# A change to a kernel

A Trainium2 kernel in raw Bass. Each change is traced through the code before it is run; then its result is given, and at the end why.

## The inputs

From the reference program:

~~~python
kernel_name = 'mk_flamingo_gated_d1_seqx_r8_996d9e'
~~~

The reference program's inputs, by name, type and shape:

~~~text
x: float32 [64, 128, 128]
ctx_768: float32 [64, 120, 96]
g_xattn: float32 [1]
g_ffn: float32 [1]
L0_xattn_Wq: float32 [128, 128]
L0_xattn_bq: float32 [128]
L0_xattn_Wk: float32 [96, 128]
L0_xattn_bk: float32 [128]
L0_xattn_Wv: float32 [96, 128]
L0_xattn_bv: float32 [128]
L0_xattn_Wo: float32 [128, 128]
L0_xattn_bo: float32 [128]
L0_ffn_n1_w: float32 [128]
L0_ffn_n2_w: float32 [128]
L0_ffn_wq: float32 [128, 128]
L0_ffn_wk: float32 [128, 128]
L0_ffn_wv: float32 [128, 128]
L0_ffn_wo: float32 [128, 128]
L0_ffn_qn_w: float32 [8]
L0_ffn_kn_w: float32 [8]
L0_ffn_gate_w: float32 [4, 128]
L0_ffn_e0_up: float32 [256, 128]
L0_ffn_e0_down: float32 [128, 256]
L0_ffn_e1_w1: float32 [256, 128]
L0_ffn_e1_w2: float32 [256, 128]
L0_ffn_e1_down: float32 [128, 256]
L0_ffn_e2_l1: float32 [256, 128]
L0_ffn_e2_l2: float32 [256, 256]
L0_ffn_e2_l3: float32 [256, 256]
L0_ffn_e2_l4: float32 [128, 256]
L0_ffn_e3_down: float32 [128, 128]
L0_ffn_e3_up: float32 [256, 128]
L0_ffn_e3_out: float32 [128, 256]
~~~

## The kernel

This version passes the check below. Parts that the changes do not touch are left out, as marked.

~~~python
from contextlib import ExitStack
import numpy as np
import concourse.bass as bass
from concourse import mybir
F32 = mybir.dt.float32
BF16 = mybir.dt.bfloat16
F32R = mybir.dt.float32r
ALU = mybir.AluOpType
ACT = mybir.ActivationFunctionType
AX = mybir.AxisListType
P = 128
SEQS = 64
KV = 120
DC = 96
H = 16
HD = 8
E = 4
HID = 256
KEEP = 32
UP = P - KEEP
G = 4
NG = SEQS // G
TOK = G * P
CT = G * KV
HT = 4
NT = H // HT
HALF = G // 2
VW = HD + 1
SPLIT = 3
HIGH_LOW = {"q": (0, 1, 0), "k": (0, 0, 1)}
LN_EPS = 1e-5
RMS_EPS = 1.1920929e-07
SCALE = float(HD) ** -0.5
MASKED = -1e30
F32_MAX = float(np.finfo(np.float32).max)
WCOLS = [("Wq", P), ("Wk", P), ("Wv", P), ("Wo", P), ("wqk", 2 * P), ("wv", P), ("wo", UP), ("gate", P),
# ... lines 37 to 39 left out
VCOLS = ["bq", "bk", "n1", "n2", "qn", "kn", "gx", "gf"]
ROWS = ["bv", "bo"]
M_FILLS = [("e1_w1", 0), ("e1_w2", 0), ("e1_w1", 1), ("e1_w2", 1), ("e2_l1", 0), ("e2_l1", 1), ("e0_up", 0), ("e0_up", 1),
           ("down", 1), ("e2_l2", 0), ("e2_l2", 1), ("down", 0), ("e3_down", 0), ("e2_l3", 0), ("e2_l3", 1),
           ("e3_up", 0), ("e3_up", 1), ("down", 2), ("down", 3)]
HID_AT = {"e1": 0, "e2_l1": 2, "e0_up": 4, "e2_l2": 0, "e3_down": 4, "e2_l3": 2, "e3_up": 0}
DOWN_OF = {0: "e0_up", 1: "e1", 2: "e2_l3", 3: "e3_up"}
RINGS = {"s1": ["s1a", "s1b"], "s2": ["s2a", "s2b"], "x": ["xa", "xb"], "pv": ["pv"], "t": ["t"]}
BANKS = [b for ring in RINGS.values() for b in ring]
def first_scores():
    tiles = {p: [(p, "s1", (b, c), "s1") for b in range(G) for c in range(NT)] for p in "AB"}
    fills = [("M", "fill", f, "x") for f in M_FILLS]
    between = {
        0: [("M", "squares", 0, None), ("B", "copy", 0, None)],
        1: [("M", "norm", 0, None), ("B", "norm", 0, None)],
        2: [("A", "base", 0, None), ("M", "xfT", 0, "x"), ("B", "hT", 0, "x"), ("A", "v", 0, "x")],
        3: [("M", "logits", 0, "x")],
        4: [("B", "qk", b, "x") for b in range(G)],
        5: [fills.pop(0), fills.pop(0)] + [("B", "squares", 0, None)],
        6: [fills.pop(0), fills.pop(0)] + [("B", "roots", 0, None)],
        7: [("B", "v", 0, "x"), fills.pop(0)],
        8: [("M", "gates", 0, None), fills.pop(0)],
        9: [("B", "scale", 0, None), ("B", "qT", 0, "x"), ("B", "kT", 0, "x")],
    }
    for i in range(10, len(tiles["A"])):
        between[i] = [fills.pop(0)]
    s = []
    for i, tile in enumerate(tiles["A"]):
        s += [tile] + between[i]
    s += [("A", "mT", 0, "x"), fills.pop(0)]
    left = len(fills)
    for i, tile in enumerate(tiles["B"]):
        s.append(tile)
        while fills and len(fills) > left * (len(tiles["B"]) - 3 - i) / (len(tiles["B"]) - 2):
            s.append(fills.pop(0))
    return s + fills + [("M", "store", 0, None), ("B", "mT", 0, "x")]
def second_scores():
    tiles = [(p, b, c) for half in range(G // HALF) for p in "AB" for b in range(half * HALF, (half + 1) * HALF) for c in range(NT)]
    later = {1: [("N", "load", 0, None), ("N", "norm", 0, None)], 6: [("N", "xT", 0, "x")], 9: [("N", "q", 0, "x")],
             11: [("N", "k", 0, "x")]}
    for i, (p, b, c) in enumerate(tiles):
        later.setdefault(i + 2, []).append((p, "pv", (b, c), "pv" if c == NT - 1 else None))
        if c == NT - 1:
            later.setdefault(i + 3, []).append((p, "oT", b, "t"))
            later.setdefault(i + 4, []).append((p, "nT", b, "x"))
            later.setdefault(i + 5, []).append((p, "wo", b, "x"))
            if p == "A" and b == G - 1:
                later.setdefault(i + 6, []).append(("A", "stats", 0, None))
    s = []
    for i in range(len(tiles) + 6):
        if i < len(tiles):
            p, b, c = tiles[i]
            s.append((p, "s2", (b, c), "s2"))
            if (p, b, c) == ("A", G - 1, NT - 1):
                s.append(("N", "stacks", 0, None))
        s += later.get(i, [])
    return s + [("B", "out", 0, None)]
def schedule_of_a_step():
    return first_scores() + second_scores()
SCHEDULE = schedule_of_a_step()
def bank_of_each_use():
    at, out = dict.fromkeys(RINGS, 0), {}
    for part, work, index, ring in SCHEDULE:
        if ring:
            out[part, work, index] = RINGS[ring][at[ring] % len(RINGS[ring])]
            at[ring] += 1
    return out
BANK = bank_of_each_use()
def uses_before(parts, key=None):
    n = dict.fromkeys(BANKS, 0)
    for part, work, index, ring in SCHEDULE:
        if (part, work, index) == key:
            break
        if ring and part in parts:
            n[BANK[part, work, index]] += 1
    return n
PARTS = "NABM"
RAMP = [(-1, "N"), (0, "NA"), (1, "NAB")]
LOOP = (2, NG - 1)
TAIL = [(NG - 1, "ABM"), (NG, "BM"), (NG + 1, "M")]
# ... lines 120 to 123 left out
        self.before = {k: uses_before(parts, k)[BANK[k]] for k in self.works if k in BANK}
        full = uses_before(PARTS)
        self.base = dict.fromkeys(BANKS, 0)
# ... lines 127 to 137 left out
    def group(self, part):
        return self.t + 1 - PARTS.index(part)
    def first(self, part):
        return self.parts != PARTS and self.group(part) == 0
    def fills(self, *key):
        return self.base[BANK[key]] + self.before[key] + 1
    def drains(self, sources, fill=None):
        uses = {}
        for key in sources:
            uses[BANK[key]] = max(uses.get(BANK[key], 0), self.before[key] + 1)
        if fill is not None:
            uses[BANK[fill]] = max(uses.get(BANK[fill], 0), self.before[fill])
        pairs = [(bank, self.base[bank] + n) for bank, n in uses.items()]
        return [(bank, n) for bank, n in pairs if not isinstance(n, int) or n > 0]
def run_steps(engine, step):
    for t, parts in RAMP:
        step(Step(t, parts))
    with engine.Fori(*LOOP) as t:
        step(Step(t, PARTS))
    for t, parts in TAIL:
        step(Step(t, parts))
def build(nc, x, ctxT, weights, vcols, rows, out):
    ctx = ExitStack()
    with ctx:
        def sb(name, shape, dt=F32):
            return ctx.enter_context(nc.sbuf_tensor(name, shape, dt))
        def sem(name):
            return ctx.enter_context(nc.semaphore(name))
        psum = {b: ctx.enter_context(nc.psum_tensor(f"ps_{b}", [P, 512], F32)) for b in BANKS}
        filled = {b: sem(f"filled_{b}") for b in BANKS}
        drained = {b: sem(f"drained_{b}") for b in BANKS}
        W = sb("W", [P, sum(n for _, n in WCOLS)])
        at, w = 0, {}
# ... lines 171 to 183 left out
        identb = sb("identb", [P, P], BF16)
        neg_half = sb("neg_half", [P, G])
        rms_eps = sb("rms_eps", [P, G])
        one = sb("one", [P, 1])
        lower = sb("lower", [P, E * E])
        above = sb("above", [P, 1, P], BF16)
        pick = {"A": sb("pickA", [P, KV], BF16), "B": sb("pickB", [P, P], BF16)}
        xt, xn, x1, xy, x2, ym = (sb(n, [P, G, P]) for n in ("xt", "xn", "x1", "xy", "x2", "ym"))
        hb = xn
        ctT = sb("ctT", [DC, CT])
        xnT, xfT = (sb(n, [P, TOK]) for n in ("xnT", "xfT"))
        hT = xnT
        keys = {"A": KV, "B": P}
        whole = sb("whole", [P, TOK])
        xf = whole[:].rearrange("p (b d) -> p b d", b=G)
        split = {o: sb("split_" + o, [P, 2, TOK], F32R) for o in "qk"}
        scratch = {p + o: nc.dram_tensor(f"scratch_{p}{o}", [P * SPLIT, TOK], F32, kind="Internal").ap() for p in "AB" for o in "qk"}
        qTb = {p: sb("qTb" + p, [P, TOK], BF16) for p in "AB"}
        kTb = {p: sb("kTb" + p, [P, G * keys[p]], BF16) for p in "AB"}
        qd = {p: sb("qd" + p, [P, NT, HT, TOK], F32R) for p in "AB"}
        kst = {p: sb("kst" + p, [P, NT, G * keys[p]], F32R) for p in "AB"}
        kd = {p: sb("kd" + p, [P, H, G * keys[p]], BF16) for p in "AB"}
        mr = {p: sb("mr" + p, [P, H, HALF, P], BF16) for p in "AB"}
        V = {p: sb("V" + p, [P, G, H, VW]) for p in "AB"}
        mpad = {p: sb("mpad" + p, [P, P]) for p in "AB"}
        mneg = {p: mpad[p][:, 0:G * H].rearrange("p (a h b) -> p a h b", a=G // HALF, h=H) for p in "AB"}
        mTb = {p: sb("mTb" + p, [G * H, P], BF16) for p in "AB"}
        qk = sb("qk", [P, G, 2 * P])
        rden = sb("rden", [P, H])
        on = sb("on", [P, P])
        onT = sb("onT", [P, P])
        hid = sb("hid", [P, 6, TOK])
        sq = hid[:, 2:4].rearrange("p a (b d) -> p (a b) d", d=2 * P)
        sqM = hid[:, 2].rearrange("p (b d) -> p b d", b=G)
        probs = hid[:, 0:4]
        th, tu = hid[:, 5], hid[:, 4]
        oT = hid[:, 4]
        stA, stB = sb("stA", [P, G, 6]), sb("stB", [P, G, 6])
        mvA, mvB = sb("mvA", [P, G, 2]), sb("mvB", [P, G, 2])
        veA, veB = sb("veA", [P, G]), sb("veB", [P, G])
        rsA = sb("rsA", [P, G])
        rB = sb("rB", [P, 6, G])
        hs, hr = sb("hs", [P, 2 * H * G]), sb("hr", [P, 2 * H * G])
# ... lines 227 to 230 left out
        gates = sb("gates", [P, G, E])
# ... lines 232 to 236 left out
        stacks_loaded = {p: sem("stacks_loaded" + p) for p in "AB"}
        m_loaded = {p: sem("m_loaded" + p) for p in "AB"}
        cast_ready = {p: sem("cast_ready" + p) for p in "AB"}
        split_ready = {o: sem("split_ready_" + o) for o in "qk"}
        split_stored = {o: sem("split_stored_" + o) for o in "qk"}
        a_stats, a_rstd, xn_ready, x1_base = (sem(n) for n in ("a_stats", "a_rstd", "xn_ready", "x1_base"))
        x1_copied, b_stats, b_pow, b_rs, hb_ready = (sem(n) for n in ("x1_copied", "b_stats", "b_pow", "b_rs", "hb_ready"))
        sq_ready, hs_ready, root_ready, hr_ready, qk_ready = (sem(n) for n in ("sq_ready", "hs_ready", "root_ready", "hr_ready", "qk_ready"))
        y_ready = sem("y_ready")
        m_sq, m_ms, m_r, xf_ready, y_copied = (sem(n) for n in ("m_sq", "m_ms", "m_r", "xf_ready", "y_copied"))
        gate_step, gate_exp, silu_tanh = (sem(n) for n in ("gate_step", "gate_exp", "silu_tanh"))
        rden_ready = sem("rden_ready")
        GROUP_KD, GROUP_STACKS, USE_STORED = 16 * H, 16 * 2 * HT, 16 * SPLIT
        def uses_of_split(st, part):
            g = st.group(part)
            if part == "M":
                return 2 * g + 4 if not isinstance(g, int) else 2 * NG if g == NG - 1 else min(2 * g + 4, 2 * NG - 1)
            if part == "N":
                return 0 if st.first("N") else 2 * g - 1
            return min(2 * g + 2, 2 * NG - 1) if isinstance(g, int) else 2 * g + 2
        SETUP_DVE, SETUP_POOL, SETUP_ACT = 1, 1, 1
        GATE_STEPS = 16
        block = ctx.enter_context(nc.Block())
        @block.sync
        def _(sp):
# ... lines 262 to 264 left out
            def store_split(st, part, to, o):
                n, g = uses_of_split(st, part), st.group(part)
                if not st.first(part):
                    sp.wait_ge(stacks_loaded[to], g * GROUP_STACKS)
                sp.wait_ge(split_ready[o], n * 2 + 2)
                width = G * keys[to] if o == "k" else TOK
                rows3 = scratch[to + o].rearrange("(p s) t -> p s t", s=SPLIT)
                for s in range(SPLIT):
                    sp.dma_start(rows3[:, s, 0:width], split[o][:, HIGH_LOW[o][s], 0:width].bitcast(F32)).then_inc(split_stored[o], 16)
            def load_stacks(st, part, to):
                n = uses_of_split(st, part)
                sp.wait_ge(split_stored["q"], n * USE_STORED + USE_STORED)
                sp.wait_ge(split_stored["k"], n * USE_STORED + USE_STORED)
                rows = HD * SPLIT
                for j in range(HT):
                    at = slice(32 * j, 32 * j + rows)
                    q, k = (scratch[to + o].rearrange("(c j r) t -> j r c t", j=HT, r=rows)[j] for o in "qk")
                    sp.dma_start(qd[to][at, :, j, :].bitcast(F32), q).then_inc(stacks_loaded[to], 16)
                    sp.dma_start(kst[to][at, :, :].bitcast(F32), k[:, :, 0:G * keys[to]]).then_inc(stacks_loaded[to], 16)
            def load_block_diagonal_keys(st, part, to):
                sp.wait_ge(cast_ready[to], st.group(part) * 2 + 2)
                for h in range(H):
                    r = slice(h * HD, h * HD + HD)
                    sp.dma_start(kd[to][r, h, :], kTb[to][r, :]).then_inc(kd_loaded[to], 16)
            def step(st):
                for part, work, index in st.works:
                    g = st.group(part)
                    if (part, work) == ("N", "load"):
                        if not st.first("N"):
                            sp.wait_ge(xn_ready, g)
                            sp.wait_ge(x1_base, g)
                            sp.wait_ge(filled[BANK["A", "v", 0]], st.fills("A", "v", 0))
                        sp.dma_start(xt[:], x[bass.ds(g * G, G), :, :].rearrange("b t d -> t b d")).then_inc(x_loaded, 16)
                        sp.dma_start(ctT[:], ctxT[:, bass.ds(g * CT, CT)]).then_inc(ctx_loaded, 16)
                    elif (part, work) == ("N", "k"):
# ... lines 300 to 311 left out
                        load_stacks(st, "B", "B")
                    elif work == "mT":
                        sp.wait_ge(drained[BANK[part, "mT", 0]], st.fills(part, "mT", 0))
                        sp.dma_start(mr[part][P - 1:P, :, :, :].rearrange("p h b q -> p (h b) q"),
                                     mTb[part][0:H * HALF, :]).then_inc(m_loaded[part], 16)
                    elif work == "s2" and index == (HALF - 1, NT - 1):
                        sp.wait_ge(filled[BANK[part, work, index]], st.fills(part, work, index))
                        sp.dma_start(mr[part][P - 1:P, :, :, :].rearrange("p h b q -> p (h b) q"),
                                     mTb[part][H * HALF:2 * H * HALF, :]).then_inc(m_loaded[part], 16)
            sp.wait_ge(setup_pool, SETUP_POOL)
            sp.wait_ge(setup_dve, SETUP_DVE)
            run_steps(sp, step)
        @block.gpsimd
        def _(pool):
            chain = [0]
            def link(ins):
                chain[0] += 1
                ins.then_inc(setup_pool_chain, 1)
                pool.wait_ge(setup_pool_chain, chain[0])
# ... lines 331 to 334 left out
            link(pool.memset(above[:], 0.0))
            link(pool.affine_select(out=above[:], in_=above[:], compare_op=ALU.is_ge, fill=MASKED, base=0,
                                    pattern=[[0, 1], [-1, P]], channel_multiplier=1))
            link(pool.tensor_copy(pick["B"][:], above[:, 0, :]))
            link(pool.affine_select(out=pick["B"][:], in_=pick["B"][:], compare_op=ALU.is_ge, fill=1.0,
                                    base=P - 2, pattern=[[0, P]], channel_multiplier=-1))
            link(pool.memset(pick["A"][:], 0.0))
            link(pool.affine_select(out=pick["A"][:], in_=pick["A"][:], compare_op=ALU.is_ge, fill=1.0,
                                    base=P - 2, pattern=[[0, KV]], channel_multiplier=-1))
            link(pool.memset(mr["A"][:], 0.0))
            link(pool.memset(mr["B"][:], 0.0))
            link(pool.affine_select(out=mr["B"][:].rearrange("p h b q -> p (h b) q"),
                                    in_=mr["B"][:].rearrange("p h b q -> p (h b) q"), compare_op=ALU.not_equal,
                                    fill=1.0, base=0, pattern=[[0, H * HALF], [-1, P]], channel_multiplier=1))
            link(pool.memset(neg_half[:], -0.5))
            link(pool.memset(rms_eps[:], RMS_EPS))
            link(pool.memset(one[:], 1.0))
# ... lines 352 to 362 left out
            def step(st):
                for part, work, index in st.works:
# ... lines 365 to 368 left out
                    elif (part, work) == ("M", "squares"):
                        pool.wait_ge(y_ready, g + 1)
                        pool.tensor_tensor(sqM, x2[:], x2[:], ALU.mult).then_inc(m_sq, 1)
                        if not st.first("M"):
                            pool.wait_ge(stored, g * 16)
                        pool.tensor_tensor(ym[:], xy[:], ones, ALU.mult).then_inc(y_copied, 1)
                    elif (part, work) == ("M", "norm"):
# ... lines 376 to 394 left out
                        pool.tensor_tensor(rB[:, 5], rB[:, 4], rB[:, 0], ALU.mult).then_inc(b_rs, 1)
                    elif (part, work) == ("A", "base"):
                        if not st.first("A"):
                            pool.wait_ge(hb_ready, g)
                            pool.wait_ge(x1_copied, g)
                        pool.wait_ge(x_loaded, g * 16 + 16)
                        pool.tensor_tensor(x1[:], xt[:], gxbo[:].rearrange("p (a d) -> p a d", a=1).to_broadcast([P, G, P]),
                                           ALU.add).then_inc(x1_base, 1)
                    elif (part, work) == ("B", "squares"):
                        for bank, n in st.drains([("B", "qk", b) for b in range(G)]):
                            pool.wait_ge(drained[bank], n)
                        if not st.first("B"):
                            pool.wait_ge(m_ms, g * 2 - 1)
                        pool.tensor_tensor(sq, qk[:], qk[:], ALU.mult).then_inc(sq_ready, 1)
                    elif (part, work) == ("M", "store"):
                        for bank, n in st.drains([("M", "fill", ("down", e)) for e in range(E)]):
                            pool.wait_ge(drained[bank], n)
# ... lines 412 to 415 left out
        def _(act):
# ... lines 417 to 431 left out
            def step(st):
                for part, work, index in st.works:
# ... lines 434 to 443 left out
                    elif (part, work) == ("M", "xfT"):
                        act.wait_ge(full, st.fills(*key))
                        nc.scalar.activation(xfT[:], bank[:], ACT.Identity, scale=col["n2"]).then_inc(done, 1)
                    elif (part, work) == ("B", "hT"):
                        act.wait_ge(full, st.fills(*key))
                        nc.scalar.activation(hT[:], bank[:], ACT.Identity, scale=col["n1"]).then_inc(done, 1)
                    elif (part, work) == ("B", "qk"):
                        act.wait_ge(full, st.fills(*key))
                        nc.scalar.activation(qk[:, index, :], bank[:, 0:2 * P], ACT.Copy).then_inc(done, 1)
                    elif (part, work) == ("B", "v"):
# ... lines 454 to 465 left out
                        nc.scalar.activation(lg[:, 3], lg[:, 2], ACT.Exp).then_inc(gate_exp, 1)
                    elif work == "mT":
                        act.wait_ge(full, st.fills(*key))
                        nc.scalar.activation(mTb[part][:], bank[0:G * H, 0:P], ACT.Copy).then_inc(done, 1)
                    elif work == "fill" and index[0] == "e1_w1":
                        if index[1]:
                            for b, n in st.drains([("M", "fill", ("e1_w1", index[1] - 1))]):
# ... lines 473 to 493 left out
        def _(dve):
            def statistics(src, stats_of, mv, ve, stats, g):
                for b in range(G):
                    ins = nc.vector.bn_stats(stats_of[:, b, :], src[:, b, :])
                ins.then_inc(stats, 1)
                dve.wait_ge(stats, g * 3 + 1)
                nc.vector.memset(sm[:, 4, 3:4], 0.0)
                for b in range(G):
                    ins = nc.vector.bn_aggr(mv[:, b, :], stats_of[:, b, :])
                ins.then_inc(stats, 1)
                dve.wait_ge(stats, g * 3 + 2)
                nc.vector.tensor_scalar(ve[:], mv[:, :, 1], LN_EPS, None, ALU.add).then_inc(stats, 1)
            def split_rows(st, part, to, o):
                key = (part, {"N": o, "B": o + "T"}[part], 0)
                width = G * keys[to] if o == "k" else TOK
                n = uses_of_split(st, part)
                if not isinstance(n, int) or n > 0:
                    dve.wait_ge(split_stored[o], n * USE_STORED)
                dve.wait_ge(drained[BANK[key]], st.fills(*key))
                nc.vector.tensor_copy(split[o][:, 0, 0:width], whole[:, 0:width]).then_inc(split_ready[o], 1)
                dve.wait_ge(split_ready[o], n * 2 + 1)
                nc.vector.tensor_tensor(split[o][:, 1, 0:width], whole[:, 0:width], split[o][:, 0, 0:width].bitcast(F32),
                                        ALU.subtract).then_inc(split_ready[o], 1)
            def step(st):
                for part, work, index in st.works:
# ... lines 519 to 530 left out
                        for b, n in st.drains([("A", "wo", b) for b in range(G)]):
                            dve.wait_ge(drained[b], n)
                        statistics(x1, stB, mvB, veB, b_stats, g)
                    elif (part, work) == ("B", "norm"):
                        if not st.first("B"):
                            dve.wait_ge(xf_ready, g)
                        dve.wait_ge(b_rs, g + 1)
                        for b in range(G):
                            nc.vector.tensor_scalar(x2[:, b, :], x1[:, b, :], mvB[:, b, 0:1], rB[:, 0, b:b + 1],
                                                    ALU.subtract, ALU.mult)
                            ins = nc.vector.tensor_scalar(hb[:, b, :], x1[:, b, :], mvB[:, b, 0:1], rB[:, 5, b:b + 1],
                                                          ALU.subtract, ALU.mult)
                        ins.then_inc(hb_ready, 1)
                    elif (part, work) == ("M", "squares"):
                        dve.wait_ge(m_sq, g + 1)
                        nc.vector.tensor_reduce(ssM[:], sqM, AX.X, ALU.add).then_inc(m_ms, 1)
                        dve.wait_ge(m_ms, g * 2 + 1)
                        nc.vector.tensor_scalar(msM[:], ssM[:], 1.0 / P, RMS_EPS, ALU.mult, ALU.add).then_inc(m_ms, 1)
                    elif (part, work) == ("M", "norm"):
                        dve.wait_ge(split_ready["k"], uses_of_split(st, "M") * 2)
                        dve.wait_ge(m_r, g + 1)
                        for b in range(G):
                            ins = nc.vector.tensor_scalar(xf[:, b, :], x2[:, b, :], rM[:, b:b + 1], None, ALU.mult)
# ... lines 554 to 562 left out
                                V["A"][0:KV, b, :, 0:HD], bank[0:KV, b * P:(b + 1) * P].rearrange("p (h d) -> p h d", h=H),
                                bv[0:KV, :].rearrange("p (h d) -> p h d", h=H), ALU.add)
                        ins.then_inc(done, 1)
                    elif (part, work) == ("B", "roots"):
                        dve.wait_ge(sq_ready, g + 1)
                        nc.vector.tensor_reduce(hs[:], sq.rearrange("p b (h d) -> p (b h) d", d=HD), AX.X, ALU.add)\
                            .then_inc(hs_ready, 1)
                        dve.wait_ge(hs_ready, g * 2 + 1)
                        nc.vector.tensor_scalar(hs[:], hs[:], 1.0 / HD, RMS_EPS, ALU.mult, ALU.add).then_inc(hs_ready, 1)
# ... lines 572 to 586 left out
                    elif work == "s1":
                        b, c = index
                        k = keys[part]
                        dve.wait_ge(full, st.fills(*key))
                        nc.vector.tensor_reduce(mneg[part][:, b // HALF, c * HT:(c + 1) * HT, b % HALF],
                                                bank[:, 0:HT * k].rearrange("p (h k) -> p h k", h=HT),
                                                AX.X, ALU.max, negate=True).then_inc(done, 1)
                    elif work == "fill" and index[0] == "e1_w2":
# ... lines 595 to 621 left out
                    elif work == "oT":
                        dve.wait_ge(full, st.fills(*key))
                        v = bank[:].rearrange("p (h e) -> p h e", h=H)
                        nc.vector.reciprocal(rden[:].rearrange("p (h a) -> p h a", a=1), v[:, :, HD:VW]).then_inc(rden_ready, 1)
                        dve.wait_ge(rden_ready, st.fills(*key))
                        nc.vector.tensor_tensor(on[:].rearrange("p (h d) -> p h d", h=H), v[:, :, 0:HD],
                                                rden[:].rearrange("p (h a) -> p h a", a=1).to_broadcast([P, H, HD]),
                                                ALU.mult).then_inc(done, 1)
# ... lines 630 to 648 left out
                def link(ins):
                    ins.then_inc(gate_step, 1)
                    n[0] += 1
                    dve.wait_ge(gate_step, g * GATE_STEPS + n[0])
                def over_experts(a):
                    return a.rearrange("p (b a) -> p b a", a=1).to_broadcast([P, G, E])
# ... lines 655 to 681 left out
                assert n[0] == GATE_STEPS
            for p in "AB":
                nc.vector.memset(qd[p][:].bitcast(F32), 0.0)
                nc.vector.memset(kst[p][:].bitcast(F32), 0.0)
                nc.vector.memset(kd[p][:], 0.0)
                nc.vector.memset(mpad[p][:], 0.0)
            nc.vector.memset(psum["pv"][:], 0.0)
# ... lines 689 to 696 left out
        def _(pe):
            pe.wait_ge(setup_dve, SETUP_DVE)
            mm = nc.tensor.matmul
            def transposes(st, key, of, n, sources=()):
                for b, v in st.drains(sources, key):
                    pe.wait_ge(drained[b], v)
                for b in range(n):
                    ins = nc.tensor.transpose(psum[BANK[key]][:, b * P:(b + 1) * P], of(b), identf[:])
                ins.then_inc(filled[BANK[key]], 1)
            def step(st):
                for part, work, index in st.works:
# ... lines 708 to 735 left out
                        for b in range(G):
                            ins = mm(bank[:, b * P:(b + 1) * P], xfT[:, b * P:(b + 1) * P], w["gate"], start=True, stop=True)
                        ins.then_inc(done, 1)
                    elif (part, work) == ("B", "hT"):
                        pe.wait_ge(hb_ready, g + 1)
                        transposes(st, key, lambda b: hb[:, b, :], G)
                    elif (part, work) == ("B", "qk"):
                        for b, v in st.drains([("B", "hT", 0)], key):
                            pe.wait_ge(drained[b], v)
                        mm(bank[:, 0:2 * P], hT[:, index * P:(index + 1) * P], w["wqk"], start=True, stop=True).then_inc(done, 1)
                    elif (part, work) == ("B", "v"):
# ... lines 747 to 773 left out
                    elif work == "s2":
                        b, c = index
                        k = keys[part]
                        if index == (0, 0):
                            pe.wait_ge(stacks_loaded[part], g * GROUP_STACKS + GROUP_STACKS)
                        if b % HALF == 0 and c == 0:
                            pe.wait_ge(m_loaded[part], g * 32 + 16 * (b // HALF) + 16)
                        for bk, v in st.drains([], key):
                            pe.wait_ge(drained[bk], v)
                        o = bank[0:k, :].rearrange("p (h q) -> p h q", h=HT)
                        mm(o, kst[part][:, c, b * k:(b + 1) * k], qd[part][:, c, :, b * P:(b + 1) * P], start=True, stop=False)
                        mm(o, pick[part][:], mr[part][:, c * HT:(c + 1) * HT, b % HALF, :], start=False, stop=True)\
                            .then_inc(done, 1)
                    elif work == "pv":
                        b, c = index
                        k = keys[part]
# ... lines 790 to 833 left out
def kernel(**inputs):
# ... lines 835 to 840 left out
    def wide(m):
        out = _np.zeros((P, m.shape[1]), m.dtype)
        out[:m.shape[0]] = m
        return out
    def chunks(m):
        return _np.concatenate([m[:P], m[P:]], axis=1)
# ... lines 847 to 853 left out
    cols = {"bq": a["bq"], "bk": a["bk"], "n1": f["n1_w"], "n2": f["n2_w"], "qn": _np.tile(f["qn_w"], H),
            "kn": _np.tile(f["kn_w"], H), "gx": _np.repeat(i["g_xattn"], P), "gf": _np.repeat(i["g_ffn"], P)}
# ... lines 856 to 863 left out
    args = [nc.dram_tensor(f"in_{n}", v.shape, mybir.dt.from_np(v.dtype), kind="ExternalInput").ap() for n, v in arrays.items()]
    o = nc.dram_tensor("out_x", (SEQS, P, P), F32, kind="ExternalOutput").ap()
# ... lines 866 to 869 left out
~~~

## The check

Each version is built for the chip and then run in the instruction-level simulator with its race detector on. The run must end, and the outputs must be finite and agree with the reference within bounds. A version can fail by a data race, a semaphore race, a deadlock, NaN or inf, wrong values, a read of memory that it has not written, or a refusal by the build. The simulator fills memory that was never written with NaN and refuses most reads of bytes that still belong to an earlier tile.

## Change 1, to the kernel above

~~~diff
--- before.py
+++ after.py
@@ -24,7 +24,6 @@
 CT = G * KV
 HT = 4
 NT = H // HT
-HALF = G // 2
 VW = HD + 1
 SPLIT = 3
 HIGH_LOW = {"q": (0, 1, 0), "k": (0, 0, 1)}
@@ -44,54 +43,62 @@
            ("e3_up", 0), ("e3_up", 1), ("down", 2), ("down", 3)]
 HID_AT = {"e1": 0, "e2_l1": 2, "e0_up": 4, "e2_l2": 0, "e3_down": 4, "e2_l3": 2, "e3_up": 0}
 DOWN_OF = {0: "e0_up", 1: "e1", 2: "e2_l3", 3: "e3_up"}
-RINGS = {"s1": ["s1a", "s1b"], "s2": ["s2a", "s2b"], "x": ["xa", "xb"], "pv": ["pv"], "t": ["t"]}
-BANKS = [b for ring in RINGS.values() for b in ring]
+RINGS = {"s1": ["s1a", "s1b"], "s2": ["s2a", "s2b"], "x": ["xa", "xb"],
+         "pvA": ["pv"], "pvB": ["pv", "s1a"], "tA": ["t"], "tB": ["t", "s1b"]}
+BANKS = ["s1a", "s1b", "s2a", "s2b", "xa", "xb", "pv", "t"]
+S1B_EARLY = 6
 def first_scores():
-    tiles = {p: [(p, "s1", (b, c), "s1") for b in range(G) for c in range(NT)] for p in "AB"}
+    a, b = ([(p, "s1", (b, c), "s1") for b in range(G) for c in range(NT)] for p in "AB")
     fills = [("M", "fill", f, "x") for f in M_FILLS]
     between = {
-        0: [("M", "squares", 0, None), ("B", "copy", 0, None)],
-        1: [("M", "norm", 0, None), ("B", "norm", 0, None)],
-        2: [("A", "base", 0, None), ("M", "xfT", 0, "x"), ("B", "hT", 0, "x"), ("A", "v", 0, "x")],
-        3: [("M", "logits", 0, "x")],
-        4: [("B", "qk", b, "x") for b in range(G)],
-        5: [fills.pop(0), fills.pop(0)] + [("B", "squares", 0, None)],
-        6: [fills.pop(0), fills.pop(0)] + [("B", "roots", 0, None)],
-        7: [("B", "v", 0, "x"), fills.pop(0)],
-        8: [("M", "gates", 0, None), fills.pop(0)],
-        9: [("B", "scale", 0, None), ("B", "qT", 0, "x"), ("B", "kT", 0, "x")],
+        0: [("M", "squares", 0, None), ("B", "roots", 0, None)],
+        1: [("B", "v", 0, "x"), ("M", "norm", 0, None)],
+        2: [("B", "scale", 0, None), ("A", "v", 0, "x")],
+        3: [("M", "copy", 0, None), ("B", "copy", 0, None), ("B", "qT", 0, "x"), ("B", "kT", 0, "x")],
+        4: [("M", "xfT", 0, "x"), ("B", "norm", 0, None)],
+        5: [("M", "logits", 0, "x"), fills.pop(0), ("A", "base", 0, None)],
+        6: [fills.pop(0)],
+        7: [fills.pop(0)],
+        8: [fills.pop(0), ("M", "gates", 0, None)],
     }
-    for i in range(10, len(tiles["A"])):
+    for i in range(9, len(a)):
         between[i] = [fills.pop(0)]
     s = []
-    for i, tile in enumerate(tiles["A"]):
+    for i, tile in enumerate(a):
         s += [tile] + between[i]
-    s += [("A", "mT", 0, "x"), fills.pop(0)]
-    left = len(fills)
-    for i, tile in enumerate(tiles["B"]):
-        s.append(tile)
-        while fills and len(fills) > left * (len(tiles["B"]) - 3 - i) / (len(tiles["B"]) - 2):
-            s.append(fills.pop(0))
-    return s + fills + [("M", "store", 0, None), ("B", "mT", 0, "x")]
+    s += [("A", "mT", 0, "x")]
+    for i, fill in enumerate(fills):
+        s += [fill] + (b[i + S1B_EARLY - len(fills):i + S1B_EARLY - len(fills) + 1] if i >= len(fills) - S1B_EARLY else [])
+    return s + [("M", "store", 0, None)]
 def second_scores():
-    tiles = [(p, b, c) for half in range(G // HALF) for p in "AB" for b in range(half * HALF, (half + 1) * HALF) for c in range(NT)]
-    later = {1: [("N", "load", 0, None), ("N", "norm", 0, None)], 6: [("N", "xT", 0, "x")], 9: [("N", "q", 0, "x")],
-             11: [("N", "k", 0, "x")]}
+    tiles = [(p, b, c) for p in "AB" for b in range(G) for c in range(NT)]
+    left = [("B", "s1", (b, c), "s1") for b in range(G) for c in range(NT)][S1B_EARLY:]
+    later = {i: [tile] for i, tile in enumerate(left)}
+    later[len(left)] = [("B", "mT", 0, "x")]
+    later[2].append(("N", "load", 0, None))
+    later[3].append(("N", "norm", 0, None))
+    later[12] = [("N", "xT", 0, "x")]
+    later[14] = [("N", "q", 0, "x")]
+    later[16] = [("N", "k", 0, "x")]
+    later[17] = [("N", "stacks", 0, None)]
     for i, (p, b, c) in enumerate(tiles):
-        later.setdefault(i + 2, []).append((p, "pv", (b, c), "pv" if c == NT - 1 else None))
+        later.setdefault(i + 2, []).append((p, "pv", (b, c), "pv" + p if c == NT - 1 else None))
         if c == NT - 1:
-            later.setdefault(i + 3, []).append((p, "oT", b, "t"))
-            later.setdefault(i + 4, []).append((p, "nT", b, "x"))
-            later.setdefault(i + 5, []).append((p, "wo", b, "x"))
-            if p == "A" and b == G - 1:
-                later.setdefault(i + 6, []).append(("A", "stats", 0, None))
+            later.setdefault(i + 4, []).append((p, "oT", b, "t" + p))
+            later.setdefault(i + 5, []).append((p, "nT", b, "x"))
+            later.setdefault(i + 6, []).append((p, "wo", b, "x"))
+    n = G * NT + 5
+    later[n + 1].append(("A", "stats", 0, None))
+    later[n + 4].append(("A", "norm", 0, None))
+    later[n + 6].append(("A", "hT", 0, "x"))
+    for b in range(G):
+        later[n + 7 + b].append(("A", "qk", b, "x"))
+    later[n + 10].append(("A", "squares", 0, None))
     s = []
     for i in range(len(tiles) + 6):
         if i < len(tiles):
             p, b, c = tiles[i]
             s.append((p, "s2", (b, c), "s2"))
-            if (p, b, c) == ("A", G - 1, NT - 1):
-                s.append(("N", "stacks", 0, None))
         s += later.get(i, [])
     return s + [("B", "out", 0, None)]
 def schedule_of_a_step():
@@ -187,12 +194,11 @@
         one = sb("one", [P, 1])
         lower = sb("lower", [P, E * E])
         above = sb("above", [P, 1, P], BF16)
-        pick = {"A": sb("pickA", [P, KV], BF16), "B": sb("pickB", [P, P], BF16)}
         xt, xn, x1, xy, x2, ym = (sb(n, [P, G, P]) for n in ("xt", "xn", "x1", "xy", "x2", "ym"))
-        hb = xn
+        hb = sb("hb", [P, G, P])
         ctT = sb("ctT", [DC, CT])
         xnT, xfT = (sb(n, [P, TOK]) for n in ("xnT", "xfT"))
-        hT = xnT
+        hT = sb("hT", [P, TOK])
         keys = {"A": KV, "B": P}
         whole = sb("whole", [P, TOK])
         xf = whole[:].rearrange("p (b d) -> p b d", b=G)
@@ -200,20 +206,19 @@
         scratch = {p + o: nc.dram_tensor(f"scratch_{p}{o}", [P * SPLIT, TOK], F32, kind="Internal").ap() for p in "AB" for o in "qk"}
         qTb = {p: sb("qTb" + p, [P, TOK], BF16) for p in "AB"}
         kTb = {p: sb("kTb" + p, [P, G * keys[p]], BF16) for p in "AB"}
-        qd = {p: sb("qd" + p, [P, NT, HT, TOK], F32R) for p in "AB"}
+        qd = {p: sb("qd" + p, [P, HT, NT, TOK], F32R) for p in "AB"}
         kst = {p: sb("kst" + p, [P, NT, G * keys[p]], F32R) for p in "AB"}
         kd = {p: sb("kd" + p, [P, H, G * keys[p]], BF16) for p in "AB"}
-        mr = {p: sb("mr" + p, [P, H, HALF, P], BF16) for p in "AB"}
         V = {p: sb("V" + p, [P, G, H, VW]) for p in "AB"}
         mpad = {p: sb("mpad" + p, [P, P]) for p in "AB"}
-        mneg = {p: mpad[p][:, 0:G * H].rearrange("p (a h b) -> p a h b", a=G // HALF, h=H) for p in "AB"}
-        mTb = {p: sb("mTb" + p, [G * H, P], BF16) for p in "AB"}
+        mneg = {p: mpad[p][:, 0:G * H].rearrange("p (j c b) -> p j c b", j=HT, c=NT) for p in "AB"}
+        mTr = {p: sb("mT" + p, [G * H, P], F32R) for p in "AB"}
         qk = sb("qk", [P, G, 2 * P])
         rden = sb("rden", [P, H])
         on = sb("on", [P, P])
         onT = sb("onT", [P, P])
         hid = sb("hid", [P, 6, TOK])
-        sq = hid[:, 2:4].rearrange("p a (b d) -> p (a b) d", d=2 * P)
+        sq = sb("sq", [P, G, 2 * P])
         sqM = hid[:, 2].rearrange("p (b d) -> p b d", b=G)
         probs = hid[:, 0:4]
         th, tu = hid[:, 5], hid[:, 4]
@@ -241,12 +246,12 @@
         split_stored = {o: sem("split_stored_" + o) for o in "qk"}
         a_stats, a_rstd, xn_ready, x1_base = (sem(n) for n in ("a_stats", "a_rstd", "xn_ready", "x1_base"))
         x1_copied, b_stats, b_pow, b_rs, hb_ready = (sem(n) for n in ("x1_copied", "b_stats", "b_pow", "b_rs", "hb_ready"))
-        sq_ready, hs_ready, root_ready, hr_ready, qk_ready = (sem(n) for n in ("sq_ready", "hs_ready", "root_ready", "hr_ready", "qk_ready"))
+        x2_ready, sq_ready, hs_ready, root_ready, hr_ready, qk_ready = (sem(n) for n in ("x2_ready", "sq_ready", "hs_ready", "root_ready", "hr_ready", "qk_ready"))
         y_ready = sem("y_ready")
         m_sq, m_ms, m_r, xf_ready, y_copied = (sem(n) for n in ("m_sq", "m_ms", "m_r", "xf_ready", "y_copied"))
         gate_step, gate_exp, silu_tanh = (sem(n) for n in ("gate_step", "gate_exp", "silu_tanh"))
-        rden_ready = sem("rden_ready")
-        GROUP_KD, GROUP_STACKS, USE_STORED = 16 * H, 16 * 2 * HT, 16 * SPLIT
+        rden_ready = {p: sem("rden_ready" + p) for p in "AB"}
+        GROUP_KD, GROUP_STACKS, GROUP_M, USE_STORED = 16 * H, 16 * 2 * HT, 16 * HT, 16 * SPLIT
         def uses_of_split(st, part):
             g = st.group(part)
             if part == "M":
@@ -279,7 +284,7 @@
                 for j in range(HT):
                     at = slice(32 * j, 32 * j + rows)
                     q, k = (scratch[to + o].rearrange("(c j r) t -> j r c t", j=HT, r=rows)[j] for o in "qk")
-                    sp.dma_start(qd[to][at, :, j, :].bitcast(F32), q).then_inc(stacks_loaded[to], 16)
+                    sp.dma_start(qd[to][at, j, :, :].bitcast(F32), q).then_inc(stacks_loaded[to], 16)
                     sp.dma_start(kst[to][at, :, :].bitcast(F32), k[:, :, 0:G * keys[to]]).then_inc(stacks_loaded[to], 16)
             def load_block_diagonal_keys(st, part, to):
                 sp.wait_ge(cast_ready[to], st.group(part) * 2 + 2)
@@ -293,7 +298,6 @@
                         if not st.first("N"):
                             sp.wait_ge(xn_ready, g)
                             sp.wait_ge(x1_base, g)
-                            sp.wait_ge(filled[BANK["A", "v", 0]], st.fills("A", "v", 0))
                         sp.dma_start(xt[:], x[bass.ds(g * G, G), :, :].rearrange("b t d -> t b d")).then_inc(x_loaded, 16)
                         sp.dma_start(ctT[:], ctxT[:, bass.ds(g * CT, CT)]).then_inc(ctx_loaded, 16)
                     elif (part, work) == ("N", "k"):
@@ -312,12 +316,10 @@
                         load_stacks(st, "B", "B")
                     elif work == "mT":
                         sp.wait_ge(drained[BANK[part, "mT", 0]], st.fills(part, "mT", 0))
-                        sp.dma_start(mr[part][P - 1:P, :, :, :].rearrange("p h b q -> p (h b) q"),
-                                     mTb[part][0:H * HALF, :]).then_inc(m_loaded[part], 16)
-                    elif work == "s2" and index == (HALF - 1, NT - 1):
-                        sp.wait_ge(filled[BANK[part, work, index]], st.fills(part, work, index))
-                        sp.dma_start(mr[part][P - 1:P, :, :, :].rearrange("p h b q -> p (h b) q"),
-                                     mTb[part][H * HALF:2 * H * HALF, :]).then_inc(m_loaded[part], 16)
+                        for j in range(HT):
+                            row = 32 * j + HD * SPLIT
+                            sp.dma_start(qd[part][row:row + 1, j, :, :].rearrange("p c (b q) -> p (c b) q", b=G).bitcast(F32),
+                                         mTr[part][j * NT * G:(j + 1) * NT * G, :].bitcast(F32)).then_inc(m_loaded[part], 16)
             sp.wait_ge(setup_pool, SETUP_POOL)
             sp.wait_ge(setup_dve, SETUP_DVE)
             run_steps(sp, step)
@@ -335,17 +337,6 @@
             link(pool.memset(above[:], 0.0))
             link(pool.affine_select(out=above[:], in_=above[:], compare_op=ALU.is_ge, fill=MASKED, base=0,
                                     pattern=[[0, 1], [-1, P]], channel_multiplier=1))
-            link(pool.tensor_copy(pick["B"][:], above[:, 0, :]))
-            link(pool.affine_select(out=pick["B"][:], in_=pick["B"][:], compare_op=ALU.is_ge, fill=1.0,
-                                    base=P - 2, pattern=[[0, P]], channel_multiplier=-1))
-            link(pool.memset(pick["A"][:], 0.0))
-            link(pool.affine_select(out=pick["A"][:], in_=pick["A"][:], compare_op=ALU.is_ge, fill=1.0,
-                                    base=P - 2, pattern=[[0, KV]], channel_multiplier=-1))
-            link(pool.memset(mr["A"][:], 0.0))
-            link(pool.memset(mr["B"][:], 0.0))
-            link(pool.affine_select(out=mr["B"][:].rearrange("p h b q -> p (h b) q"),
-                                    in_=mr["B"][:].rearrange("p h b q -> p (h b) q"), compare_op=ALU.not_equal,
-                                    fill=1.0, base=0, pattern=[[0, H * HALF], [-1, P]], channel_multiplier=1))
             link(pool.memset(neg_half[:], -0.5))
             link(pool.memset(rms_eps[:], RMS_EPS))
             link(pool.memset(one[:], 1.0))
@@ -369,6 +360,7 @@
                     elif (part, work) == ("M", "squares"):
                         pool.wait_ge(y_ready, g + 1)
                         pool.tensor_tensor(sqM, x2[:], x2[:], ALU.mult).then_inc(m_sq, 1)
+                    elif (part, work) == ("M", "copy"):
                         if not st.first("M"):
                             pool.wait_ge(stored, g * 16)
                         pool.tensor_tensor(ym[:], xy[:], ones, ALU.mult).then_inc(y_copied, 1)
@@ -395,17 +387,15 @@
                         pool.tensor_tensor(rB[:, 5], rB[:, 4], rB[:, 0], ALU.mult).then_inc(b_rs, 1)
                     elif (part, work) == ("A", "base"):
                         if not st.first("A"):
-                            pool.wait_ge(hb_ready, g)
+                            pool.wait_ge(x2_ready, g)
                             pool.wait_ge(x1_copied, g)
                         pool.wait_ge(x_loaded, g * 16 + 16)
                         pool.tensor_tensor(x1[:], xt[:], gxbo[:].rearrange("p (a d) -> p a d", a=1).to_broadcast([P, G, P]),
                                            ALU.add).then_inc(x1_base, 1)
-                    elif (part, work) == ("B", "squares"):
-                        for bank, n in st.drains([("B", "qk", b) for b in range(G)]):
+                    elif (part, work) == ("A", "squares"):
+                        for bank, n in st.drains([("A", "qk", b) for b in range(G)]):
                             pool.wait_ge(drained[bank], n)
-                        if not st.first("B"):
-                            pool.wait_ge(m_ms, g * 2 - 1)
-                        pool.tensor_tensor(sq, qk[:], qk[:], ALU.mult).then_inc(sq_ready, 1)
+                        pool.tensor_tensor(sq[:], qk[:], qk[:], ALU.mult).then_inc(sq_ready, 1)
                     elif (part, work) == ("M", "store"):
                         for bank, n in st.drains([("M", "fill", ("down", e)) for e in range(E)]):
                             pool.wait_ge(drained[bank], n)
@@ -444,10 +434,10 @@
                     elif (part, work) == ("M", "xfT"):
                         act.wait_ge(full, st.fills(*key))
                         nc.scalar.activation(xfT[:], bank[:], ACT.Identity, scale=col["n2"]).then_inc(done, 1)
-                    elif (part, work) == ("B", "hT"):
+                    elif (part, work) == ("A", "hT"):
                         act.wait_ge(full, st.fills(*key))
                         nc.scalar.activation(hT[:], bank[:], ACT.Identity, scale=col["n1"]).then_inc(done, 1)
-                    elif (part, work) == ("B", "qk"):
+                    elif (part, work) == ("A", "qk"):
                         act.wait_ge(full, st.fills(*key))
                         nc.scalar.activation(qk[:, index, :], bank[:, 0:2 * P], ACT.Copy).then_inc(done, 1)
                     elif (part, work) == ("B", "v"):
@@ -466,7 +456,7 @@
                         nc.scalar.activation(lg[:, 3], lg[:, 2], ACT.Exp).then_inc(gate_exp, 1)
                     elif work == "mT":
                         act.wait_ge(full, st.fills(*key))
-                        nc.scalar.activation(mTb[part][:], bank[0:G * H, 0:P], ACT.Copy).then_inc(done, 1)
+                        nc.scalar.activation(mTr[part][:], bank[0:G * H, 0:P], ACT.Copy).then_inc(done, 1)
                     elif work == "fill" and index[0] == "e1_w1":
                         if index[1]:
                             for b, n in st.drains([("M", "fill", ("e1_w1", index[1] - 1))]):
@@ -531,16 +521,19 @@
                         for b, n in st.drains([("A", "wo", b) for b in range(G)]):
                             dve.wait_ge(drained[b], n)
                         statistics(x1, stB, mvB, veB, b_stats, g)
+                    elif (part, work) == ("A", "norm"):
+                        dve.wait_ge(b_rs, g + 1)
+                        for b in range(G):
+                            ins = nc.vector.tensor_scalar(hb[:, b, :], x1[:, b, :], mvB[:, b, 0:1], rB[:, 5, b:b + 1],
+                                                          ALU.subtract, ALU.mult)
+                        ins.then_inc(hb_ready, 1)
                     elif (part, work) == ("B", "norm"):
                         if not st.first("B"):
                             dve.wait_ge(xf_ready, g)
-                        dve.wait_ge(b_rs, g + 1)
-                        for b in range(G):
-                            nc.vector.tensor_scalar(x2[:, b, :], x1[:, b, :], mvB[:, b, 0:1], rB[:, 0, b:b + 1],
-                                                    ALU.subtract, ALU.mult)
-                            ins = nc.vector.tensor_scalar(hb[:, b, :], x1[:, b, :], mvB[:, b, 0:1], rB[:, 5, b:b + 1],
+                        for b in range(G):
+                            ins = nc.vector.tensor_scalar(x2[:, b, :], x1[:, b, :], mvB[:, b, 0:1], rB[:, 0, b:b + 1],
                                                           ALU.subtract, ALU.mult)
-                        ins.then_inc(hb_ready, 1)
+                        ins.then_inc(x2_ready, 1)
                     elif (part, work) == ("M", "squares"):
                         dve.wait_ge(m_sq, g + 1)
                         nc.vector.tensor_reduce(ssM[:], sqM, AX.X, ALU.add).then_inc(m_ms, 1)
@@ -563,9 +556,9 @@
                                 V["A"][0:KV, b, :, 0:HD], bank[0:KV, b * P:(b + 1) * P].rearrange("p (h d) -> p h d", h=H),
                                 bv[0:KV, :].rearrange("p (h d) -> p h d", h=H), ALU.add)
                         ins.then_inc(done, 1)
-                    elif (part, work) == ("B", "roots"):
+                    elif (part, work) == ("A", "squares"):
                         dve.wait_ge(sq_ready, g + 1)
-                        nc.vector.tensor_reduce(hs[:], sq.rearrange("p b (h d) -> p (b h) d", d=HD), AX.X, ALU.add)\
+                        nc.vector.tensor_reduce(hs[:], sq[:].rearrange("p b (h d) -> p (b h) d", d=HD), AX.X, ALU.add)\
                             .then_inc(hs_ready, 1)
                         dve.wait_ge(hs_ready, g * 2 + 1)
                         nc.vector.tensor_scalar(hs[:], hs[:], 1.0 / HD, RMS_EPS, ALU.mult, ALU.add).then_inc(hs_ready, 1)
@@ -588,7 +581,7 @@
                         b, c = index
                         k = keys[part]
                         dve.wait_ge(full, st.fills(*key))
-                        nc.vector.tensor_reduce(mneg[part][:, b // HALF, c * HT:(c + 1) * HT, b % HALF],
+                        nc.vector.tensor_reduce(mneg[part][:, :, c, b],
                                                 bank[:, 0:HT * k].rearrange("p (h k) -> p h k", h=HT),
                                                 AX.X, ALU.max, negate=True).then_inc(done, 1)
                     elif work == "fill" and index[0] == "e1_w2":
@@ -622,8 +615,8 @@
                     elif work == "oT":
                         dve.wait_ge(full, st.fills(*key))
                         v = bank[:].rearrange("p (h e) -> p h e", h=H)
-                        nc.vector.reciprocal(rden[:].rearrange("p (h a) -> p h a", a=1), v[:, :, HD:VW]).then_inc(rden_ready, 1)
-                        dve.wait_ge(rden_ready, st.fills(*key))
+                        nc.vector.reciprocal(rden[:].rearrange("p (h a) -> p h a", a=1), v[:, :, HD:VW]).then_inc(rden_ready[part], 1)
+                        dve.wait_ge(rden_ready[part], g * G + index + 1)
                         nc.vector.tensor_tensor(on[:].rearrange("p (h d) -> p h d", h=H), v[:, :, 0:HD],
                                                 rden[:].rearrange("p (h a) -> p h a", a=1).to_broadcast([P, H, HD]),
                                                 ALU.mult).then_inc(done, 1)
@@ -682,7 +675,7 @@
                 assert n[0] == GATE_STEPS
             for p in "AB":
                 nc.vector.memset(qd[p][:].bitcast(F32), 0.0)
-                nc.vector.memset(kst[p][:].bitcast(F32), 0.0)
+                nc.vector.memset(kst[p][:].bitcast(F32), 1.0)
                 nc.vector.memset(kd[p][:], 0.0)
                 nc.vector.memset(mpad[p][:], 0.0)
             nc.vector.memset(psum["pv"][:], 0.0)
@@ -736,11 +729,11 @@
                         for b in range(G):
                             ins = mm(bank[:, b * P:(b + 1) * P], xfT[:, b * P:(b + 1) * P], w["gate"], start=True, stop=True)
                         ins.then_inc(done, 1)
-                    elif (part, work) == ("B", "hT"):
+                    elif (part, work) == ("A", "hT"):
                         pe.wait_ge(hb_ready, g + 1)
                         transposes(st, key, lambda b: hb[:, b, :], G)
-                    elif (part, work) == ("B", "qk"):
-                        for b, v in st.drains([("B", "hT", 0)], key):
+                    elif (part, work) == ("A", "qk"):
+                        for b, v in st.drains([("A", "hT", 0)], key):
                             pe.wait_ge(drained[b], v)
                         mm(bank[:, 0:2 * P], hT[:, index * P:(index + 1) * P], w["wqk"], start=True, stop=True).then_inc(done, 1)
                     elif (part, work) == ("B", "v"):
@@ -776,14 +769,16 @@
                         k = keys[part]
                         if index == (0, 0):
                             pe.wait_ge(stacks_loaded[part], g * GROUP_STACKS + GROUP_STACKS)
-                        if b % HALF == 0 and c == 0:
-                            pe.wait_ge(m_loaded[part], g * 32 + 16 * (b // HALF) + 16)
+                            pe.wait_ge(m_loaded[part], g * GROUP_M + GROUP_M)
                         for bk, v in st.drains([], key):
                             pe.wait_ge(drained[bk], v)
                         o = bank[0:k, :].rearrange("p (h q) -> p h q", h=HT)
-                        mm(o, kst[part][:, c, b * k:(b + 1) * k], qd[part][:, c, :, b * P:(b + 1) * P], start=True, stop=False)
-                        mm(o, pick[part][:], mr[part][:, c * HT:(c + 1) * HT, b % HALF, :], start=False, stop=True)\
-                            .then_inc(done, 1)
+                        ins = mm(o, kst[part][:, c, b * k:(b + 1) * k], qd[part][:, :, c, b * P:(b + 1) * P],
+                                 start=True, stop=part == "A")
+                        if part == "B":
+                            ins = mm(o, above[:, 0, :], identb[:].rearrange("p (a q) -> p a q", a=1).to_broadcast([P, HT, P]),
+                                     start=False, stop=True)
+                        ins.then_inc(done, 1)
                     elif work == "pv":
                         b, c = index
                         k = keys[part]
~~~

### Trace

1. Hunks, in order.
 - `HALF` is removed.
 - `RINGS` gets `pvA/pvB/tA/tB`; `pvB` adds bank `s1a` and `tB` adds `s1b`. `BANKS` becomes a literal list.
 - `first_scores` is reordered. B's roots move to slot 0, v to 1, scale to 2, qT/kT to 3 and norm to 4. M's norm stays at 1, copy is at 3 and xfT moves to 4. Only six B tiles stay early.
 - `second_scores` holds ten B s1 tiles, B mT, N's work, and A's norm, hT, qk and squares.
 - `pick` and `mr` go. `hb`, `hT` and `sq` become their own buffers.
 - `qd` becomes (j, c). `mneg` becomes (j, c, b). `mTb` becomes the F32R `mTr`.
 - Semaphores: `x2_ready`, two `rden_ready`, `GROUP_M`.
 - SP: m rows go into `qd`, and the `filled` wait on A v goes.
 - Pool, ACT, DVE and PE: handlers are renamed from B to A, `kst` is memset to 1.0, and s2 uses one or two matmuls.

2. Banks. B tiles start at s1 use 16, so tile 0 is on `s1a` and tile 14 is the last on `s1a`. `pvB` alternates pv, s1a, pv, s1a for b = 0..3. The last B s1 tile is at i = 9 and the first B pv at i = 18. Each fill waits for its bank's earlier drains through `drains`, so at most one drain per bank is outstanding, even though DVE and another engine both increment `drained["s1a"]`. Only `psum["pv"]` is memset, but B's s1 tiles cover all 512 columns of `s1a` (4 × 128) before its first pv use. The bytes pv does not write are therefore finite leftovers, and `v[:, :, 0:HD]` and `HD:VW` skip them. How pv picks its bank for c < 3 is in left-out lines.

3. `rden_ready[part]` waits for `g * G + index + 1`. Each part adds 4 per group, so group 0 gives 1..4 and group 1 gives 5..8. That agrees.

4. m rows. `mneg[part][:, :, c, b]` is [P, 4], and the transposed row is j*16 + c*4 + b. The DMA for j takes rows 16j..16j+15 into `qd` partition 32j+24, as (c b) q. `kst` rows 24..31 hold 1.0 and `qd` rows 25..31 hold 0, so exactly m is added for head (c, j). Four DMAs of 16 make 64 = `GROUP_M`. The overwrite of `mTr` follows PE's wait on `m_loaded` in the previous s2, then PE's later mT fill. Closed.

5. Causal mask. `above[p, k]` is MASKED for k > p. `mm(o, above, identb)` gives above[q, k] at (k, q), and the step-0 moving operand has 512 columns. A needs no mask. The first matmul is `start=True`, and the second accumulates on the same 128 partitions.

6. Is the wait removed from N's load missed? `ctT` is read by A v at slot 2. SP passes A's mT entry first, with `sp.wait_ge(drained[BANK[part, "mT", 0]], ...)`. PE fills mT after A v, and the Trainium skill's TensorE page says MATMULs complete in program order. That holds also in step 0, where A base does not wait on `x2_ready`.

7. A base. It overwrites `x1` after `x2_ready >= g` and `x1_copied >= g`. DVE's A norm of that group comes earlier on DVE than the x2 writes, so both readers are covered. B norm reads `rB[:, 0]`, and DVE already waited on `b_rs` in A norm one step before.

8. New `sq`: Pool's next write follows A qk, which needs `hb_ready` from DVE, issued after DVE's previous reduce.

9. `whole` is shared, and the reorder touches it. The line `xf = whole[:].rearrange("p (b d) -> p b d", b=G)` is unchanged. M norm writes it: `nc.vector.tensor_scalar(xf[:, b, :], x2[:, b, :], rM...)`. In the split path, `split_rows` waits `drained[BANK[key]]` for ("B", "qT", 0), and later ("B", "kT", 0), then reads `whole[:, 0:width]`. So the drains of qT and kT write `whole`.

10. Old order: M norm at slot 1, M xfT at 2, B qT and kT at 9. PE transposed `xf` before it filled qT, so a full qT bank proved that `xf` had been read. New order: M norm at 1, B qT and kT at 3, M xfT at 4. Does anything keep `xf` alive until xfT?

11. The x ring from the start of the step runs: B v xa, A v xb, qT xa, kT xb, xfT xa. In `transposes`, xfT waits for `before` drains of xa, which count B v and qT. So before xfT may write its bank, qT has been drained, and that drain put q into `whole`. By the time PE reads `xf`, M's normalised rows have been overwritten. `M` norm waits only on `split_ready["k"]` for earlier uses: in step 2, M group 0 waits for 2*0 + 4 = 4 uses, 8 increments, all from before B's qT of that step. Nothing writes `xf` again afterwards.

12. Order against kT: its bank is xb, so xfT's fill wait does not include it. The drain of kT writes `whole` once q has been split (`split_ready["q"]`), while PE may be reading the same bytes for xfT. PE's printed waits name neither kT's drain nor the split, and the kT fill precedes xfT on PE, so a full kT bank no longer shows that xfT is done. The read and the write are unordered.

13. First trip where it applies: steps -1, 0 and 1 have no M, so the pair first meets in step 2, the first pass of `Fori(2, NG - 1)`, with M group 0 and B group 1. The PE lines of xfT are left out, but `xf` has no other evident consumer, and B norm's wait on `xf_ready` belongs to the same chain.

14. Could a hidden wait save it? A wait of the qT drain on xfT being filled would meet PE's xfT waiting for qT's drain on xa, and the two would block each other. A wait of only kT's drain on xfT would remove the overlap but still leave q in `whole`, which gives wrong values. No ordering of the printed schedule gives a correct `xf`.

15. Remaining places. `on` is rewritten at oT(b+1), eight slots after tile i, while nT is at i+5 on PE, so that closes. `oT` in `hid[:, 4]` is rewritten after pv at i+6, and its transposes are at i+4, so that closes too.

16. Weighing. The bank, mask and m-row work holds. The schedule places M xfT after B qT and kT while `xf` still lives in `whole`. With the race detector on, the unordered pair, PE reading `whole` and the kT drain writing it, should be reported before the outputs are compared. Wrong values come second, and a hang comes third, should an unseen wait exist. The forecast is a data race on `whole` in step 2.

Verdict before the run: it fails with a data race (chance of passing: 6 in 100).

### Result

The version failed with a data race.

~~~text
RaceCondition: Single-core race (core 0)
WRITE(whole) without proper synchronization with prior op READ(whole) which is PE instruction #471, but this WRITE is only synchronized with PE instructions through #469.
Prior Instruction I-3677 :  PE Matmult wait:S[drained_xa]>=R[PE_tmp_3674] out=[dt.float32@ps_xa_set:[[512, 128], [1, 128]]] in=[dt.float32@identf_set:[[128, 128], [1, 128]], dt.float32@whole_set:[[512, 128], [1, 128]]] start_tensor_calc=True stop_tensor_calc=True is_transpose=True tile_size=(128, 128) tile_position=(0, 0) 
Current Instruction I-952 : ACT Activation wait:S[split_ready_q]>=R[Activation_tmp_949] out=[dt.float32@whole_set:[[512, 128], [1, 512]]] in=[dt.float32@ps_xb_set:[[512, 128], [1, 512]], 0, dt.float32@vc_set+5:[[8, 128], [1, 1]], 0] func=ActivationFunctionType.Identity  update:S[drained_xb]++1
~~~

## Trying a fix

Steps 10 to 12 found this fault. PE instruction #471 is an xfT transpose of `whole` that waits on `drained_xa`; I-952 is the kT drain from `ps_xb`, ordered with PE only through #469. A repair must place xfT before both refills of `whole`, as the old schedule did; waits alone cannot.

~~~diff
--- before.py
+++ after.py
@@ -55,6 +55,6 @@
         1: [("B", "v", 0, "x"), ("M", "norm", 0, None)],
         2: [("B", "scale", 0, None), ("A", "v", 0, "x")],
-        3: [("M", "copy", 0, None), ("B", "copy", 0, None), ("B", "qT", 0, "x"), ("B", "kT", 0, "x")],
-        4: [("M", "xfT", 0, "x"), ("B", "norm", 0, None)],
+        3: [("M", "copy", 0, None), ("B", "copy", 0, None), ("M", "xfT", 0, "x"), ("B", "qT", 0, "x"), ("B", "kT", 0, "x")],
+        4: [("B", "norm", 0, None)],
         5: [("M", "logits", 0, "x"), fills.pop(0), ("A", "base", 0, None)],
         6: [fills.pop(0)],
~~~

PE now fills xfT before qT and kT, so a full qT bank proves that `xf` was read before either drain writes `whole`. The x ring becomes xfT on xa, qT on xb, kT on xa; logits stays on xb, and all counts follow from `SCHEDULE`. M norm already precedes xfT on DVE, so no cycle of waits is evident. No space is added. The main risk is a second fault in the moved A and B work that rests on left-out lines. Chance of passing: 72 in 100.

The patched version passed the check.

The pass confirms that xfT ahead of qT and kT is enough within this check; the patched version was not run on a chip. It cures the fault and gives up the place of the qT and kT fills ahead of xfT. Slot 2, after M norm, would be another place for xfT (not run). The try says that a repair must place xfT before both refills, which is too strong: a buffer of its own for `xf` would also part the read from both writes, at the cost of SBUF space. Its "M norm already precedes xfT on DVE" names one engine for both: M norm runs on DVE, but the transposes of xfT run on PE.

## Why change 1 failed

A write must be ordered after an earlier read of the same bytes. The rule comes from the code and the check's race detector. Before the change xfT stood in slot 2 and qT and kT in slot 9, so in PE order a full qT bank implied that `xf` had been read. After it, PE filled both banks before xfT, so neither full bank showed that `xf` had been read. A chip would be harmed too: if the qT drain writes `whole`, as `split_rows` implies, q is there before PE transposes it, even if the kT overlap is ordered (not run).

The trace in hindsight. The forecast was right, and for the real cause. Steps 11 and 12 decided it, and both hold. Steps 9 and 13 rested in part on left-out lines: that the qT and kT drains write `whole`, and that xfT's PE lines read `xf`. The message settles the kT write and the xfT read, while the qT write stays inferred from `split_rows`. Step 14 argued about possible unseen waits, and the message rules out one that orders the kT drain after xfT. It does not print which trip of the loop was running. Steps 11 and 14 also named a second effect, q overwriting `xf` before PE reads it, which the message does not report. The patched version removes both effects by order alone, since xfT is filled before either drain can begin.

To carry over. When a schedule is reordered, list each buffer that two stages share as views, and check that the first write of one stage is still ordered, by some chain of queue order and waits, after the last read of the other.
